# A change to a kernel

A Trainium2 kernel in raw Bass. Each change is traced through the code before it is run; then its result is given, and at the end why.

## The inputs

From the reference program:

~~~python
kernel_name = 'mk_macaron_d2_jaxref_r8_d2c130'
~~~

The reference program's inputs, by name, type and shape:

~~~text
L0_attn_x: float32 [8, 512, 128]
L0_attn_W_in: float32 [400, 128]
L0_attn_conv_w: float32 [384, 4]
L0_attn_conv_b: float32 [384]
L0_attn_A_param: float32 [16]
L0_attn_dt_bias: float32 [16]
L0_attn_W_out: float32 [128, 128]
L0_ffn_w_gate: float32 [8, 128]
L0_ffn_W1: float32 [8, 128, 512]
L0_ffn_b1: float32 [8, 512]
L0_ffn_W2: float32 [8, 512, 128]
L0_ffn_b2: float32 [8, 128]
L1_attn_W_q: float32 [128, 128]
L1_attn_W_k: float32 [128, 128]
L1_attn_W_v: float32 [128, 128]
L1_ffn_wqkv: float32 [2, 128, 1536]
L1_ffn_q_scale: float32 [2, 64]
L1_ffn_k_scale: float32 [2, 64]
L1_ffn_wo: float32 [2, 512, 128]
L1_ffn_ln_g: float32 [2, 128]
L1_ffn_ln_b: float32 [2, 128]
L1_ffn_w1: float32 [2, 128, 682]
L1_ffn_b1: float32 [2, 682]
L1_ffn_w2: float32 [2, 341, 128]
L1_ffn_b2: float32 [2, 128]
~~~

## The kernel

This version passes the check below. Parts that the changes do not touch are left out, as marked.

~~~python
import math
from contextlib import ExitStack
import numpy as np
import concourse.bass as bass
from concourse import mybir
F32 = mybir.dt.float32
F32R = mybir.dt.float32r
BF16 = mybir.dt.bfloat16
ALU = mybir.AluOpType
ACT = mybir.ActivationFunctionType
AX = mybir.AxisListType
P = 128
NB = 8
T = 512
TT = T // P
# ... lines 16 to 26 left out
MC = 3
# ... lines 28 to 31 left out
HALVES = 2
# ... lines 33 to 35 left out
HTILE = 40
NTILE = HALVES * HTILE
RING = 4
# ... lines 39 to 46 left out
SS_SCALE = 65536.0
# ... lines 48 to 52 left out
START = 1
class Phase(ExitStack):
    def __init__(self, nc):
        super().__init__()
        self.nc, self.sems, self.from_zero = nc, [], []
        self.callback(self.clear)
    def sem(self, name):
        self.sems.append(self.nc.alloc_semaphore(name=name))
        return self.sems[-1]
    def zero_sem(self, name):
        self.from_zero.append(self.nc.alloc_semaphore(name=name))
        return self.from_zero[-1]
    def block(self):
        engines = (self.nc.tensor, self.nc.scalar, self.nc.vector, self.nc.gpsimd)
        for i, s in enumerate(self.sems):
            engines[i % len(engines)].sem_inc(s, START)
        self.nc.all_engine_barrier()
        return self.enter_context(self.nc.Block())
    def clear(self):
        if self.sems or self.from_zero:
            self.nc.clear_and_free_semaphores(self.sems + self.from_zero)
            self.nc.all_engine_barrier()
# ... lines 75 to 86 left out
def store_phase(nc, m, out):
    with Phase(nc) as c:
        xout = c.enter_context(nc.sbuf_tensor("out_tokens", [P, NB * TT, P], F32))
        turned = c.sem("out_turned")
        ready = c.sem("out_ready")
        written = c.sem("out_written")
        block = c.enter_context(nc.Block())
        dst = out.rearrange("b (t p) d -> p (b t) d", p=P)
        @block.tensor
        def _(pe):
            for b in range(NB):
                if b >= 2:
                    pe.wait_ge(ready, b - 1)
                for t in range(TT):
                    col = b * T + t * P
                    tr = pe.transpose(m.ps[:, b % 2, t * P:(t + 1) * P], m.x[:, col:col + P], m.ident[:])
                tr.then_inc(turned, 1)
        @block.scalar
        def _(act):
            for b in range(NB):
                act.wait_ge(turned, b + 1)
                act.activation(xout[:, b * TT:(b + 1) * TT, :].rearrange("p t d -> p (t d)"),
                               m.ps[:, b % 2, :], ACT.Copy).then_inc(ready, 1)
        @block.sync
        def _(sp):
            for b in range(NB):
                sp.wait_ge(ready, b + 1)
                sp.dma_start(dst[:, b * TT:(b + 1) * TT, :], xout[:, b * TT:(b + 1) * TT, :]).then_inc(written, 16)
            sp.wait_ge(written, 16 * NB)
class Norm:
    def __init__(self, nc, c, m, name, cb, vb, shift=False, switch=False):
        self.m, self.cb, self.vb, self.shift, self.switch = m, cb, vb, shift, switch
        sb = lambda n: c.enter_context(nc.sbuf_tensor(f"{name}_{n}", [P, T], F32))
        self.xs, self.sq, self.rstd, self.out = sb("xs"), sb("sq"), sb("rstd"), sb("xn")
        sem = lambda n: c.sem(f"{name}_{n}")
# ... lines 122 to 128 left out
    def take(self, eng, n, src, b, after=None):
# ... lines 130 to 135 left out
    def centre(self, pe, n, src=None):
        if src is None:
            pe.wait_ge(self.taken, START + (n + 1) * (1 + self.shift))
        pe.wait_ge(self.normed, START + n)
        pe.matmul(self.m.ps[:, self.cb, :], self.m.center[:], self.xs[:] if src is None else src, start=True,
                  stop=True).then_inc(self.centred, 1)
# ... lines 142 to 145 left out
    def variance(self, pe, n):
        pe.wait_ge(self.squared, START + n + 1)
        pe.wait_ge(self.logged, START + n)
        pe.matmul(self.m.ps[:, self.vb, :], self.m.mean_of[:], self.sq[:], start=True, stop=True).then_inc(self.varied, 1)
    def scale(self, act, n):
# ... lines 151 to 154 left out
        act.activation(self.rstd[:], self.m.ps[:, self.vb, :], ACT.Ln, bias=self.m.eps[:, 0:1]).then_inc(self.logged, 1)
        act.wait_ge(self.logged, START + n + 1)
        act.activation(self.rstd[:], self.rstd[:], ACT.Exp, scale=-0.5).then_inc(self.scaled, 1)
    def norm(self, dve, n, out=None):
        dve.wait_ge(self.scaled, START + n + 1)
        dve.tensor_tensor(self.out[:] if out is None else out, self.m.ps[:, self.cb, :], self.rstd[:],
                          ALU.mult).then_inc(self.normed, 1)
def held(nc, engine, table, lo, n, top):
    return nc.values_load_multi_w_load_instructions(
        table[0:1, bass.ds(lo, n)], engines=(engine,), min_val=0, max_val=top,
# ... lines 165 to 171 stand in the diff
    GROUPS = [(0, 1), (1, NH_SEQ), (NH_SEQ, NB)]
    HALF = GROUPS.index((NH_SEQ, NB))
    AT = [sum((hi - lo) * TT * NE + NE for lo, hi in GROUPS[:i]) for i in range(len(GROUPS))]
    MOST = max(hi - lo for lo, hi in GROUPS) * TT
    group_of = [i for i, (lo, hi) in enumerate(GROUPS) for b in range(lo, hi)]
    first = app == 0
    with Phase(nc) as c:
        name = f"moe{app}"
        sb = lambda n, s, d=F32: c.enter_context(nc.sbuf_tensor(f"{name}_{n}", s, d))
        sem = lambda n: c.sem(f"{name}_{n}")
        xs = sb("xs", [P, RING, GROUP, WIDE])
        goal = sb("goal", [P, NTILE + GROUP], mybir.dt.uint32)
        xh, xl = sb("xh", [P, 2, GROUP, P], F32R), sb("xl", [P, 2, GROUP, P], F32R)
        bench = sb("bench", [P, NB * T])
        pre = bench[:, :2 * T].rearrange("p (i t) -> p i t", i=2)
# ... lines 187 to 189 left out
        x_turned, xh_done, split, up_done, biased = (sem(n) for n in ("x_turned", "xh_done", "split", "up_done", "biased"))
        y_copied, aimed = sem("y_copied"), sem("aimed")
        scattered = [c.zero_sem(f"{name}_scattered{h}") for h in range(HALVES)]
        gelued, g_turned, gh_done, gl_done, down_done, y_done = (
            sem(n) for n in ("gelued", "g_turned", "gh_done", "gl_done", "down_done", "y_done"))
        x_in = [sem(f"x_in{i}") for i in range(RING)]
# ... lines 196 to 215 left out
        tails = sb("tails", [1, HALVES, NE], mybir.dt.int32)
        turned, kept, scored, meaned, squared, logged, deviated = (
            sem(n) for n in ("turned", "kept", "scored", "meaned", "squared", "logged", "deviated"))
# ... lines 219 to 224 stand in the diff
                    for k in range(TOP)]
            raw2 = [xs[:].rearrange("q r t d -> q (r t d)")[:, :NE // 2 * T], sb("raw_w2", [P, NE // 2 * T])[:]]
            raw2 = [t.rearrange("q (e k d) -> q e k d", k=HC, d=P) for t in raw2]
# ... lines 228 to 234 left out
        block = c.block()
# ... lines 236 to 239 left out
        def source(b):
            if first:
                return tokens[:, b * TT:(b + 1) * TT, :]
            return m.ps[:, b % TURNS, :].rearrange("p (t d) -> p t d", d=P)
        @block.tensor
        def _(pe):
            def turn(b):
                if first:
                    pe.wait_ge(tok_in[b], START + 16)
                    if b >= TURNS:
                        pe.wait_ge(kept, START + b - TURNS + 1)
                elif b >= TURNS:
                    pe.wait_ge(normed, START + b - TURNS + 1)
                for t in range(TT):
                    col = b * T + t * P
                    tr = pe.transpose(m.ps[:, b % TURNS, t * P:(t + 1) * P], tokens[:, b * TT + t, :] if first else m.x[:, col:col + P],
                                      m.ident[:])
                tr.then_inc(turned, 1)
            def score(b):
# ... lines 259 to 261 left out
                if i >= len(LB):
                    pe.wait_ge(peeled, START + i - len(LB) + 1)
# ... lines 264 to 268 left out
            def ranks(i):
# ... lines 270 to 272 left out
                if i >= len(PB):
                    pe.wait_ge(indexed, START + i - len(PB) + 1)
# ... lines 275 to 281 left out
            def turn_x(i, k):
                pe.wait_ge(x_in[k % RING], START + 16 * GROUP * (i + k // RING + 1))
                pe.wait_ge(split, START + RING * i + k)
                for t in range(GROUP):
                    tr = pe.transpose(m.ps[:, XB, t * P:(t + 1) * P], xs[:, k % RING, t, :P], m.ident[:])
                tr.then_inc(x_turned, 1)
            def up(i, q, e):
                if q % GROUP == 0:
                    pe.wait_ge(split, START + RING * i + q // GROUP + 1)
                pe.wait_ge(biased, START + ROUND * i + q - 1)
# ... lines 292 to 296 left out
            def turn_g(i, q):
                pe.wait_ge(gelued, START + ROUND * i + q + 1)
                pe.wait_ge(gl_done, START + ROUND * i + q - 1)
                for k in range(HC):
                    tr = pe.transpose(m.ps[:, GB[q % 2], k * P:(k + 1) * P], g[:, q % 2, k, :], m.ident[:])
                tr.then_inc(g_turned, 1)
            def down(i, q, e):
                pe.wait_ge(gl_done, START + ROUND * i + q + 1)
# ... lines 305 to 322 left out
            if first:
                pe.wait_ge(gate_in, START + 32)
                pe.matmul(m.ps[:, CB, :NE], m.center[:], w.gate[:], start=True, stop=True).then_inc(gate_done, 1)
# ... lines 326 to 352 left out
            with pe.Fori(0, NR - 1) as b:
                round_of(b + 1)
            es = held(nc, mybir.EngineType.PE, route.owner, NTILE, GROUP, NE - 1)
            turn_g(NR - 1, ROUND - 2)
            down(NR - 1, ROUND - 3, es[GROUP - 3])
# ... lines 358 to 363 stand in the diff
                if not first:
                    return
                act.wait_ge(turned, START + b + 1)
                act.activation(m.x[:, b * T:(b + 1) * T], m.ps[:, b % TURNS, :], ACT.Copy).then_inc(kept, 1)
            def deviations(b):
                act.wait_ge(meaned, START + b + 1)
                for t in range(TT):
                    at = b * TT + t
                    sq = act.activation(squares[b % NH_SEQ][:, t, :], source(b)[:, t, :], ACT.Square, bias=nmean[:, at:at + 1],
                                        accum_out=spread[:, at:at + 1])
                sq.then_inc(squared, 1)
            def scales(i):
                at = by_tile(*GROUPS[i])
                act.wait_ge(squared, START + GROUPS[i][1])
                act.activation(spread_log[:, at], spread[:, at], ACT.Ln, bias=m.eps[:, 0:1], scale=1.0 / P).then_inc(logged, 1)
                act.wait_ge(logged, START + i + 1)
                act.activation(rstd[:, at], spread_log[:, at], ACT.Exp, scale=-0.5).then_inc(deviated, 1)
# ... lines 381 to 383 left out
            def double(b):
                act.wait_ge(normed, START + b + 1)
                act.activation(route.xt[:, 1, b, :, :P], route.xt[:, 0, b, :, :P], ACT.Copy).then_inc(doubled, 1)
            def weight_uppers():
                for i, e in enumerate(parts):
                    act.wait_ge(w1_in[i], START + 16)
                    act.activation(w.w1h[:, e, :], raw1_of(e), ACT.Copy).then_inc(hi_done, 1)
                    act.wait_ge(w2_in[i], START + 16 * PART)
                    act.activation(w.w2[:, e, :, 0, :], raw2_of(e), ACT.Copy).then_inc(hi_done, 1)
# ... lines 393 to 402 left out
            if first:
                act.wait_ge(gate_done, START + 1)
                act.activation(w.gate_c[:], m.ps[:, CB, :NE], ACT.Copy).then_inc(gate_kept, 1)
# ... lines 406 to 429 left out
            def keep_x(i, k):
                act.wait_ge(x_turned, START + RING * i + k + 1)
                act.activation(xh[:, k % 2, :, :].rearrange("p t d -> p (t d)"), m.ps[:, XB, :], ACT.Copy).then_inc(xh_done, 1)
            def gelu(i, q):
                act.wait_ge(biased, START + ROUND * i + q + 1)
                act.wait_ge(g_turned, START + ROUND * i + q - 1)
                act.activation(g[:, q % 2, :, :].rearrange("p k d -> p (k d)"), pre[:, q % 2, :], ACT.Gelu).then_inc(gelued, 1)
            def upper(i, q):
                act.wait_ge(g_turned, START + ROUND * i + q + 1)
                act.wait_ge(down_done, START + ROUND * i + q - 1)
                act.activation(gh[:, q % 2, :, :].rearrange("p k d -> p (k d)"), m.ps[:, GB[q % 2], :],
                               ACT.Copy).then_inc(gh_done, 1)
# ... lines 442 to 450 left out
            round_of(0, first=True)
            with act.Fori(0, NR - 1) as b:
# ... lines 453 to 458 stand in the diff
            def step(ins_, wait=True):
                ins_.then_inc(chain, 1)
# ... lines 461 to 463 left out
            def means(b):
# ... lines 465 to 467 left out
                else:
                    dve.wait_ge(turned, START + b + 1)
                step(dve.tensor_reduce(sums[:, at], source(b), AX.X, ALU.add))
                dve.tensor_scalar(nmean[:, at], sums[:, at], -1.0 / P, None, ALU.mult).then_inc(meaned, 1)
            def gates(i):
# ... lines 473 to 477 left out
                step(dve.tensor_tensor(z, m.ps[:, LB[i % len(LB)], lo * TT * NE:hi * TT * NE].rearrange("p (t e) -> p t e", e=NE),
# ... lines 479 to 624 left out
            def keep_x(i, k):
                dve.wait_ge(xh_done, START + RING * i + k + 1)
                dve.tensor_copy(goal[:, bass.ds(ROUND * i + GROUP * k, GROUP)], xs[:, k % RING, :, P]).then_inc(aimed, 1)
                dve.tensor_tensor(xl[:, k % 2, :, :].rearrange("p t d -> p (t d)"), m.ps[:, XB, :],
                                  xh[:, k % 2, :, :].rearrange("p t d -> p (t d)"), ALU.subtract).then_inc(split, 1)
            def bias(i, q, e):
                dve.wait_ge(up_done, START + ROUND * i + q + 1)
                dve.wait_ge(gelued, START + ROUND * i + q - 1)
                dve.tensor_tensor(pre[:, q % 2, :], m.ps[:, UB[q % 2], :], w.b1[:, bass.ds(e * T, T)], ALU.add).then_inc(biased, 1)
            def lower(i, q):
                dve.wait_ge(gh_done, START + ROUND * i + q + 1)
                dve.tensor_tensor(gl[:, q % 2, :, :].rearrange("p k d -> p (k d)"), m.ps[:, GB[q % 2], :],
                                  gh[:, q % 2, :, :].rearrange("p k d -> p (k d)"), ALU.subtract).then_inc(gl_done, 1)
# ... lines 638 to 644 left out
            def round_of(i, first=False):
                es = held(nc, mybir.EngineType.DVE, route.owner, ROUND * i, ROUND + GROUP, NE - 1)
                for q in range(ROUND):
                    if q >= 4 or not first:
                        keep_y(*((i, q - 4) if q >= 4 else (i - 1, ROUND + q - 4)), es[q])
                    bias(i, q, es[q + GROUP])
# ... lines 651 to 657 left out
            with dve.Fori(0, NR - 2) as b:
                round_of(b + 2)
            es = held(nc, mybir.EngineType.DVE, route.owner, NTILE, GROUP, NE - 1)
            keep_y(NR - 1, ROUND - 4, es[0])
            lower(NR - 1, ROUND - 2)
            keep_y(NR - 1, ROUND - 3, es[1])
# ... lines 664 to 669 stand in the diff
                pool.indirect_dma_start(
                    x_sorted[:, :], bass.IndirectOffsetOnAxis(ap=route.index[:, n, k, t:t + 1], axis=0),
                    route.xt[:, k, n, t, :], None).then_inc(scattered[n // NH_SEQ], 16)
# ... lines 673 to 678 left out
            for i, (lo, hi) in enumerate(GROUPS[:HALF]):
# ... lines 680 to 705 left out
        def _(sp):
            def load(n, at):
                if n == HTILE // GROUP:
                    sp.wait_ge(scattered[1], 16 * TOP * TT * (NB - NH_SEQ))
                    sp.wait_ge(m.tail_out[1], 16 * NE * (app + 1))
                if n >= RING:
                    sp.wait_ge(x_turned, START + n - RING + 1)
                    sp.wait_ge(aimed, START + n - RING + 1)
                for t in range(GROUP):
                    sp.dma_start(xs[:, n % RING, t, :], x_sorted[bass.ds(at[t], P), :]).then_inc(x_in[n % RING], 16)
            def rows_of(n):
                return held(nc, mybir.EngineType.SP, route.rows, GROUP * (n + 1), GROUP, ROWS - P)
            def results(h):
                for i in range(ROUND):
                    sp.wait_ge(y_out[i], 16 * len(range(i, HTILE * (h + 1), ROUND)))
                for n in range(h * NH_SEQ, (h + 1) * NH_SEQ):
                    sp.dma_start(route.yg[:, n, :, :, :].rearrange("q k t d -> q (k t) d"),
                                 y_tokens[n * TOP * T:(n + 1) * TOP * T, :].rearrange("(s p) d -> p s d", p=P)).then_inc(m.y_in[n], 16)
            LAST = NTILE // GROUP
            if first:
                sp.dma_start(m.ident[:], consts["ident"]).then_inc(ident_in, 16)
                for b in range(NB):
                    sp.dma_start(tokens[:, b * TT:(b + 1) * TT, :], x_in_hbm[b].rearrange("(t p) d -> p t d", p=P)).then_inc(tok_in[b], 16)
                for i, e in enumerate(parts):
# ... lines 730 to 748 left out
            sp.wait_ge(m.tail_out[0], 16 * NE * (app + 1))
            for n in range(LAST + RING):
                load(n, rows_of(n))
            results(0)
# ... lines 753 to 796 stand in the diff
    route.index, route.share = sb("index", [P, NB, TOP, TT], mybir.dt.uint32), sb("share", [P, NB, TOP, TT])
    route.owner, route.rows = sb("owner", [1, NTAB + GROUP], mybir.dt.int32), sb("rows", [1, NTAB + GROUP], mybir.dt.int32)
    route.pool = sb("pool", [P, PAIRS // P * WIDE])
    route.yg = route.pool[:, :PAIRS].rearrange("q (n k t d) -> q n k t d", n=NB, k=TOP, d=P)
    route.xt = route.pool[:].rearrange("q (k n t d) -> q k n t d", k=TOP, n=NB, d=WIDE)
    return route
def moe_weights(nc, c):
    w = Mem()
    sb = lambda n, s, d=F32: c.enter_context(nc.sbuf_tensor(n, s, d))
# ... lines 806 to 810 left out
def ssm_phase(nc, m, ins, route):
    with Phase(nc) as c:
        sb = lambda n, s, d=F32: c.enter_context(nc.sbuf_tensor(f"ssm_{n}", s, d))
        sem = lambda n: c.sem(f"ssm_{n}")
# ... lines 815 to 817 left out
        XB = [4, 5]
# ... lines 819 to 840 left out
        rn_ready, yb_done, out_done, x_done, y_kept = sem("rn_ready"), sem("yb_done"), sem("out_done"), sem("x_done"), sem("y_kept")
        rnormed, raw_done, cx_done, cum_done = sem("rnormed"), sem("raw_done"), sem("cx_done"), sem("cum_done")
        block = c.block()
# ... lines 844 to 848 left out
        def _(sp):
            for t, n in LOADS:
                sp.dma_start(t[:], ins[n]).then_inc(ins_in, 16)
            sp.wait_ge(zeroed, START + 1)
            sp.dma_start(w_dt[:, P - NH:P], ins["ssm_w_dt"]).then_inc(ins_in, 16)
            for t, n in LATE_LOADS:
                sp.dma_start(t[:], ins[n]).then_inc(late_in, 16)
        ALL_IN = 16 * (len(LOADS) + 1)
        @block.gpsimd
        def _(pool):
            pool.memset(w_dt[:], 0.0).then_inc(zeroed, 1)
            pool.memset(raw[:, :, 0:3], 0.0).then_inc(zeroed, 1)
        @block.tensor
        def _(pe):
# ... lines 863 to 898 left out
            for b in range(NB + 1):
# ... lines 900 to 903 left out
                if b > 0:
                    pe.wait_ge(yb_done, START + b)
                    if b > 2:
                        pe.wait_ge(x_done, START + b - 2)
                    pe.matmul(m.ps[:, 2 + b % 2, :], w_out[:], yb[:, (b - 1) % 2, :], start=True, stop=True).then_inc(out_done, 1)
        @block.scalar
        def _(act):
            def softplus(i):
                act.wait_ge(absd, START + 2 - i)
                act.activation(ez[:, i, :], az[:, i, :], ACT.Exp, scale=-1.0).then_inc(exped, 1)
                act.wait_ge(exped, START + 2 - i)
                act.activation(lz[:, i, :], ez[:, i, :], ACT.Ln, bias=1.0).then_inc(logged, 1)
            def decays(i):
                act.wait_ge(cum_done, START + 2 - i)
                act.activation(fall[:, i, :], cum[:, i, :], ACT.Exp, scale=-1.0).then_inc(curves, 1)
                act.activation(grow[:, i, :], cum[:, i, :], ACT.Exp).then_inc(curves, 1)
            act.preload_act_table_set(EXP_LN)
            for b in range(NB):
                ln.square(act, b)
                ln.scale(act, b)
                if b == 0:
                    act.wait_ge(conved, START + 3)
                    act.wait_ge(zeroed, START + 2)
                    for k in range(3):
                        act.activation(raw[:, k, 3:], m.ps[:, CONV + k, :], ACT.Copy).then_inc(raw_done, 1)
# ... lines 929 to 935 left out
        def _(dve):
# ... lines 937 to 1003 left out
            for b in range(NB + 1):
# ... lines 1005 to 1009 left out
                if b > 0:
                    dve.wait_ge(out_done, START + b)
                    xb = m.x[:, (b - 1) * T:b * T]
                    dve.tensor_tensor(xb, m.ps[:, 2 + b % 2, :], xb, ALU.add).then_inc(x_done, 1)
EXP_LN = "natural_log_exp_and_others"
GELU = "gelu_and_others"
def entry_phase(nc, m, app):
    with Phase(nc) as c:
        WAYS = 4
        lns = [Norm(nc, c, m, f"entry{app}_{i}", 2 * i, 2 * i + 1) for i in range(WAYS)]
        block = c.block()
        @block.tensor
        def _(pe):
            for b in range(NB + 2):
                if b < NB:
                    lns[b % WAYS].centre(pe, b // WAYS, m.x[:, b * T:(b + 1) * T])
                if b >= 2:
                    lns[(b - 2) % WAYS].variance(pe, (b - 2) // WAYS)
        @block.scalar
        def _(act):
            act.preload_act_table_set(EXP_LN)
            for b in range(NB + 2):
                if b < NB:
                    lns[b % WAYS].square(act, b // WAYS)
                if b >= 2:
                    lns[(b - 2) % WAYS].scale(act, (b - 2) // WAYS)
        @block.vector
        def _(dve):
            for b in range(NB):
                lns[b % WAYS].norm(dve, b // WAYS, m.u[:, b * T:(b + 1) * T])
def gated_weights(nc, c, m):
    ws = []
    sb = lambda n, s, d=F32: c.enter_context(nc.sbuf_tensor(n, s, d))
    m.both_bf, m.masks = sb("both_bf", [P, P], BF16), sb("masks_bf", [P, 2, T], BF16)
    m.tiny, m.unscale = sb("tiny", [P, 1]), sb("unscale", [P, 2])
    for l in range(2):
# ... lines 1046 to 1048 left out
        w.w1h, w.w1l = sb(f"w1_h{l}", [P, 2 * HID], F32R), sb(f"w1_l{l}", [P, 2 * HID], F32R)
        w.w2 = sb(f"w2_{l}", [P, MC, P])
        w.bias, w.b2 = sb(f"w1_bias{l}", [P, 2 * MC]), sb(f"b2_{l}", [P, 1])
# ... lines 1052 to 1068 stand in the diff
        block = c.block()
        REST = 16 * (3 + 2 * 4)
        @block.sync
        def _(sp):
            for l in range(2):
                sp.dma_start(raws[:, l, :], ins["L1_ffn_wqkv"][l]).then_inc(raw_in[l], 16)
                sp.dma_start(raw1s[:, l, :], ins["L1_ffn_w1"][l]).then_inc(raw_in[l], 16)
            for l, w in enumerate(ws):
# ... lines 1077 to 1082 stand in the diff
        def _(pool):
            def weights(l):
                w, raw, raw1 = ws[l], raws[:, l, :], raw1s[:, l, :]
                pool.wait_ge(raw_in[l], START + 32)
                pairs = [(raw, w.h[:].rearrange("p k t -> p (k t)"), w.l[:].rearrange("p k t -> p (k t)"))]
                done = split_weights(pool, pairs, steps[l], START)
                pool.wait_ge(rest_in, START + REST)
                pool.tensor_tensor(w.tables[:], w.tables[:], scales[:, l, :, :].unsqueeze(1).to_broadcast([P, TT, 4, DH]),
                                  ALU.mult).then_inc(steps[l], 1)
                pool.wait_ge(biased, START + l + 1)
                pool.tensor_scalar(raw1, raw1, lnw[:, l, 0:1], None, ALU.mult).then_inc(steps[l], 1)
                pool.wait_ge(steps[l], done + 2)
                split_weights(pool, [(raw1, w.w1h[:], w.w1l[:])], steps[l], done + 2)
            weights(1)
            pool.wait_ge(extras_in, START + 16)
# ... lines 1098 to 1119 stand in the diff
                pairs = [(raw, w.h[:].rearrange("p k t -> p (k t)"), w.l[:].rearrange("p k t -> p (k t)"))]
                done = split_weights(dve, pairs, steps[l], START)
                dve.wait_ge(rest_in, START + REST)
                dve.tensor_tensor(w.tables[:], w.tables[:], scales[:, l, :, :].unsqueeze(1).to_broadcast([P, TT, 4, DH]),
                                  ALU.mult).then_inc(steps[l], 1)
                dve.wait_ge(biased, START + l + 1)
                dve.tensor_scalar(raw1, raw1, lnw[:, l, 0:1], None, ALU.mult).then_inc(steps[l], 1)
# ... lines 1127 to 1133 stand in the diff
            dve.memset(m.unscale[:, 0:1], 8 * math.log(2.0) + math.log(8.0))
            dve.memset(m.unscale[:, 1:2], 8 * math.log(2.0))
            dve.memset(m.u[:, NB * T:], 0.0)
            for k in range(2):
# ... lines 1138 to 1155 stand in the diff
                pe.wait_ge(rest_in, START + REST)
                pe.wait_ge(cleared, START + 1)
                pe.wait_ge(raw_in[l], START + 32)
                for i in range(2 * MC):
                    lo = (i // MC) * HID + (i % MC) * MW
                    n = min(MW, HID - (i % MC) * MW)
# ... lines 1162 to 1184 stand in the diff
            act.dma_start(lnw[:], ins["ln_w"]).then_inc(rest_in, 16)
            act.dma_start(b1[:], ins["b1_gated"]).then_inc(rest_in, 16)
            for w in ws:
                act.dma_start(w.tables[:], ins["rotary"]).then_inc(rest_in, 16)
            act.dma_start(raw_masks[:], ins["masks"]).then_inc(extras_in, 16)
            act.preload_act_table_set(EXP_LN)
            for n in range(1, NB + 2):
                if n <= NB:
                    lns[(n - 1) % WAYS].square(act, (n - 1) // WAYS)
                if n >= 2:
                    lns[(n - 2) % WAYS].scale(act, (n - 2) // WAYS)
def macaron_phase(nc, m, app, ws, route):
    A, K, S, O, V, F, G = 0, 1, 2, 4, 5, 6, 7
# ... lines 1198 to 1205 left out
    with Phase(nc) as c:
        name = f"mac{app}"
        sb = lambda n, s, d=F32: c.enter_context(nc.sbuf_tensor(f"{name}_{n}", s, d))
        sem = lambda n: c.sem(f"{name}_{n}")
# ... lines 1210 to 1212 left out
        turned = spare[:, :4 * T].rearrange("q (i k t) -> q i k t", i=2, k=2)
# ... lines 1214 to 1226 left out
        taken, hi_done, split = sem("taken"), sem("hi_done"), sem("split")
# ... lines 1228 to 1239 left out
        up_done, gelued, gated, down_done, f_added, x_done = (
            sem("up_done"), sem("gelued"), sem("gated"), sem("down_done"), sem("f_added"), sem("x_done"))
        block = c.block()
# ... lines 1243 to 1246 left out
        def _(pe):
            def project(k, j, t, lay, which):
# ... lines 1249 to 1259 left out
                if which == 1 and t % 2 == 0:
                    pe.wait_ge(split, START + 2 * j + t // 2 + 1)
# ... lines 1262 to 1266 left out
            def turn_qk(k, t):
# ... lines 1268 to 1272 left out
                for which, kept, done in ((1, kt_kept, k_turned), (0, qt_kept, q_turned)):
                    if not live(k + 1):
                        pe.wait_ge(kept, START + k)
                    for p in range(HP):
                        tr = pe.transpose(m.ps[:, A + which, p * P:(p + 1) * P], qkn[:, t % 2, which, p * P:(p + 1) * P], m.ident[:])
                    tr.then_inc(done, 1)
# ... lines 1279 to 1304 left out
            def turn_probs(n, r):
# ... lines 1306 to 1308 left out
                for p in range(HP):
                    tr = pe.transpose(m.ps[:, S + r, p * P:(p + 1) * P], probs[:, r, p, :], m.ident[:])
                tr.then_inc(pt_done[r], 1)
# ... lines 1312 to 1334 left out
            def centre(j):
                if not there(j):
                    return
                pe.wait_ge(f_taken, START + 2 * (j + 1))
                if there(j - 1):
                    pe.wait_ge(gated, START + MC * (j - 1) + 2)
                pe.matmul(m.ps[:, F, :], m.center[:], fs[:], start=True, stop=True).then_inc(f_centred, 1)
            def variance(j):
                if not there(j):
                    return
                pe.wait_ge(f_squared, START + j + 1)
                pe.wait_ge(gated, START + MC * j)
                pe.matmul(m.ps[:, G, :], m.mean_of[:], fq[:], start=True, stop=True).then_inc(f_varied, 1)
# ... lines 1348 to 1407 left out
        def _(act):
# ... lines 1409 to 1414 left out
            def scale(k):
# ... lines 1416 to 1419 left out
                act.activation(rn[:], ss[:], ACT.Ln, bias=m.tiny[:, 0:1], scale=SS_SCALE).then_inc(ss_logged, 1)
                act.wait_ge(ss_logged, START + k + 1)
                act.activation(rn[:], rn[:], ACT.Exp, scale=-0.5, bias=m.unscale[:, 1:2]).then_inc(rn_done, 1)
            def keep_v(k, j, t):
# ... lines 1424 to 1430 left out
                act.activation(v[:, t, :, :].rearrange("q h d -> q (h d)"), m.ps[:, V, :], ACT.Copy).then_inc(v_kept, 1)
            def keep_kt(k, t):
# ... lines 1433 to 1437 left out
                act.activation(kt[:, :, WIN + t * P:WIN + (t + 1) * P], m.ps[:, K, :].rearrange("q (p k) -> q p k", k=P),
                               ACT.Copy).then_inc(kt_kept, 1)
            def exps(k, r):
# ... lines 1441 to 1444 left out
                for p in range(HP):
                    e = act.activation(probs[:, r, p, :], m.ps[:, S + r, p * P:(p + 1) * P], ACT.Exp,
                                       bias=nmax[:, r, p:p + 1], accum_out=psum[:, r, p:p + 1])
# ... lines 1448 to 1471 left out
            def gelu(j, lay, i):
# ... lines 1473 to 1477 left out
                act.activation(gate[:width[i], i, :], m.ps[:width[i], (F, G, V)[i], :], ACT.Gelu,
                               bias=w.bias[:width[i], MC + i:MC + i + 1]).then_inc(gelued, 1)
# ... lines 1480 to 1645 left out
        def _(pool):
# ... lines 1647 to 1688 left out
            def add(k):
                if not live(k):
                    return
                pool.wait_ge(rotated, START + k + 1)
                pool.wait_ge(normed, START + k)
                pool.tensor_tensor(sums[:], turned[:, 0, :, :], turned[:, 1, :, :], ALU.add).then_inc(added, 1)
            def norm(k, t):
                if not live(k):
                    return
                pool.wait_ge(clipped, START + k + 1)
                pool.wait_ge(added, START + k + 1)
                if live(k - 2):
                    pool.wait_ge(q_turned, START + k - 1)
                    pool.wait_ge(k_turned, START + k - 1)
                pool.tensor_tensor(qkn[:, t % 2, :, :].rearrange("q k (h d) -> q k h d", d=DH),
                                   sums[:].rearrange("q k (h d) -> q k h d", d=DH),
                                   rc[:].unsqueeze(3).to_broadcast([P, 2, NHD, DH]), ALU.mult).then_inc(normed, 1)
            def share(k, r):
# ... lines 1707 to 1717 left out
            def item(i, lay=None):
                for t in range(NT):
# ... lines 1720 to 1734 left out
                    if t == 0 and there(i - 1):
                        settle(n)
                        if there(i + 1):
                            pool.wait_ge(split, START + 2 * (i + 1) + 1)
# ... lines 1739 to 1761 left out
        def _(sp):
            def even(j, t):
                k = j * NT + t
                sp.wait_ge(v_kept, START + k + 1)
                sp.wait_ge(pv_done, PV_BASE + k - NT + 1)
                if t > 0:
                    sp.dma_start(v_even[:P // 2, t, :, :], v[P // 2:, t - 1, :, :]).then_inc(v_copied[t], 16)
                sp.dma_start(v_even[P // 2:, t, :, :], v[:P // 2, t, :, :]).then_inc(v_copied[t], 16)
            sp.wait_ge(zeroed, START + 2)
            with sp.Fori(0, NI) as j:
                for t in range(NT):
                    even(j, t)
            for t in range(NT):
                sp.wait_ge(v_copied[t], START + V_MOVES[t] * NI)
def global_phase(nc, m, ins):
    with Phase(nc) as c:
        sb = lambda n, s, d=F32: c.enter_context(nc.sbuf_tensor(f"glob_{n}", s, d))
        sem = lambda n: c.sem(f"glob_{n}")
# ... lines 1780 to 1786 left out
        w_in, steps, hi_done, split, projected = sem("w_in"), sem("steps"), sem("hi_done"), sem("split"), sem("projected")
        squared, v_kept, ss_done, ss_logged, rn_done = sem("squared"), sem("v_kept"), sem("ss_done"), sem("ss_logged"), sem("rn_done")
        k_scaled, q_scaled, feated, x_done = sem("k_scaled"), sem("q_scaled"), sem("feated"), sem("x_done")
        block = c.block()
        Q, K, V, SS = 2, 3, 4, 5
        @block.sync
        def _(sp):
            sp.dma_start(raw[:], ins["qkv_global"]).then_inc(w_in, 16)
        @block.gpsimd
        def _(pool):
            ln.take(pool, 0, m.x, 0)
            ln.take(pool, 1, m.x, 1)
            with pool.Fori(0, NB) as b:
                ln.take(pool, b + 2, m.x, b + 2)
        @block.tensor
        def _(pe):
            ln.centre(pe, 0)
            ln.variance(pe, 0)
            ln.centre(pe, 1)
            with pe.Fori(0, NB) as b:
                ln.variance(pe, b + 1)
                pe.wait_ge(split, START + b + 1)
                for k in (1, 0, 2):
                    if k == Q - 2:
                        pe.wait_ge(q_scaled, START + b)
                    if k == K - 2:
                        pe.wait_ge(k_scaled, START + b)
                    if k == V - 2:
                        pe.wait_ge(v_kept, START + b)
                    mm3(pe, m.ps[:, Q + k, :], (wh[:, k, :], wl[:, k, :]), (xh[:], xl[:])).then_inc(projected, 1)
                for i in (1, 0):
                    pe.wait_ge(squared, START + 2 * b + 2 - i)
                    pe.wait_ge(ss_logged, START + 2 * b)
                    pe.matmul(m.ps[:, SS + i, :], ones[:], squares[:, i, :], start=True, stop=True).then_inc(ss_done, 1)
                ln.centre(pe, b + 2)
        @block.scalar
        def _(act):
            act.preload_act_table_set(EXP_LN)
            ln.square(act, 0)
            ln.scale(act, 0)
            ln.square(act, 1)
            with act.Fori(0, NB) as b:
                ln.scale(act, b + 1)
                for i in (1, 0):
                    act.wait_ge(projected, START + 3 * b + 2 - i)
                    act.wait_ge(ss_done, START + 2 * b)
                    act.activation(squares[:, i, :], m.ps[:, Q + i, :], ACT.Square).then_inc(squared, 1)
                act.wait_ge(projected, START + 3 * b + 3)
                act.wait_ge(feated, START + b)
                act.activation(v[:], m.ps[:, V, :], ACT.Copy).then_inc(v_kept, 1)
                for i in (1, 0):
                    act.wait_ge(ss_done, START + 2 * b + 2 - i)
                    act.wait_ge(k_scaled, START + b)
                    act.wait_ge(q_scaled, START + b)
                    act.activation(rn[:, i, :], m.ps[:, SS + i, :], ACT.Ln, bias=m.tiny[:, 0:1],
                                   scale=SS_SCALE).then_inc(ss_logged, 1)
                    act.wait_ge(ss_logged, START + 2 * b + 2 - i)
                    act.activation(rn[:, i, :], rn[:, i, :], ACT.Exp, scale=-0.5,
                                   bias=m.unscale[:, 1:2]).then_inc(rn_done, 1)
                ln.square(act, b + 2)
        @block.vector
        def _(dve):
            def halves(n):
# ... lines 1850 to 1853 left out
                dve.tensor_tensor(xl[:], ln.out[:], xh[:], ALU.subtract).then_inc(split, 1)
# ... lines 1855 to 1859 left out
            with dve.Fori(0, NB) as b:
                dve.wait_ge(split, START + b + 1)
# ... lines 1862 to 1870 left out
                dve.wait_ge(x_done, START + b)
# ... lines 1872 to 1876 left out
                dve.scalar_tensor_tensor(out=seq(m.x, b), in0=qn[:], scalar=feat[:, 0:1], in1=seq(m.x, b),
                                         op0=ALU.mult, op1=ALU.add).then_inc(x_done, 1)
IDENT = np.eye(P, dtype=np.float32)
def constants():
# ... lines 1881 to 1889 left out
    k["before"] = np.tile((e[None, :] < e[:, None]).astype(np.float32), (P, 1, 1))
# ... lines 1891 to 1915 left out
    scale = (base[None, :] ** power[:, None]).astype(f32)
    cos, sin = np.cos(freqs), np.sin(freqs)
    tab = []
    for sc, by in ((scale, f32(8.0)), (1.0 / scale, f32(1.0))):
# ... lines 1920 to 1923 left out
def build(nc, ins, out):
    with ExitStack() as c:
        m = Mem()
        sb = lambda n, s, d=F32: c.enter_context(nc.sbuf_tensor(n, s, d))
        m.x = sb("x", [P, (NB + 2) * T])
        m.ident, m.center, m.mean_of = sb("ident", [P, P]), sb("center", [P, P]), sb("mean_of", [P, P])
        m.eps, m.before = sb("eps", [P, 1]), sb("before", [P, NE, NE])
        m.ps = c.enter_context(nc.psum_tensor("banks", [P, 8, T], F32))
# ... lines 1932 to 1937 left out
        route = moe_route(nc, c)
        far = c.enter_context(Phase(nc))
        m.tail_out, m.y_in = [far.zero_sem(f"tail_out{h}") for h in range(HALVES)], [far.zero_sem(f"y_in{n}") for n in range(NB)]
# ... lines 1941 to 1953 stand in the diff
            macaron_phase(nc, m, 1, ws, route)
        store_phase(nc, m, out)
# ... lines 1956 to 1985 left out
USED = ["L0_attn_x", "L0_ffn_W1", "L0_ffn_W2", "gate_t", "b1_flat", "b2_flat", "before", "base0", "steps", "ids", "order", "low", "ident", "center",
# ... lines 1987 to 1989 left out
def kernel(**inputs):
# ... lines 1991 to 1996 left out
    ins = {n: nc.dram_tensor(f"in_{n}", a[n].shape, mybir.dt.from_np(a[n].dtype), kind="ExternalInput").ap() for n in USED}
# ... lines 1998 to 2001 left out
~~~

## The check

Each version is built for the chip and then run in the instruction-level simulator with its race detector on. The run must end, and the outputs must be finite and agree with the reference within bounds. A version can fail by a data race, a semaphore race, a deadlock, NaN or inf, wrong values, a read of memory that it has not written, or a refusal by the build. The simulator fills memory that was never written with NaN and refuses most reads of bytes that still belong to an earlier tile.

## Change 1, to the kernel above

~~~diff
--- before.py
+++ after.py
@@ -165,7 +165,7 @@
         skip_runtime_bounds_check_because="the table is made of counts that the shapes bound")[1]
 def moe_phase(nc, m, app, w, route, x_sorted, y_tokens, x_in_hbm, consts):
     XB, UB, GB, YB = 0, [1, 2], [3, 4], [5, 6]
-    TURNS, LB, PB, CB = 4, (4, 7), (5, 6), 6
+    TURNS, LB, PB, CB, BACK = 4, (4, 7), (5, 6), 6, (7, 0)
     ROUND = RING * GROUP
     NR = NTILE // ROUND
     PART = 2
@@ -219,6 +219,8 @@
         peeled, exped, selected, ranked, indexed, normed, doubled = (
             sem(n) for n in ("peeled", "exped", "selected", "ranked", "indexed", "normed", "doubled"))
         tailed, tabled, marked, chain = sem("tailed"), sem("tabled"), sem("marked"), sem("chain")
+        acc = pre.rearrange("p i (t d) -> p i t d", d=P)
+        first_done, summed, back, x_done = sem("first_done"), sem("summed"), sem("back"), sem("x_done")
         if first:
             tokens = bench[:].rearrange("p (s d) -> p s d", d=P)
             raw1 = [route.xt[:, k, NH_SEQ:, :, :].rearrange("q n t d -> q (n t d)")[:, :NE // 2 * T].rearrange("q (e t) -> q e t", t=T)
@@ -358,6 +360,14 @@
             turn_g(NR - 1, ROUND - 1)
             down(NR - 1, ROUND - 2, es[GROUP - 2])
             down(NR - 1, ROUND - 1, es[GROUP - 1])
+            pe.wait_ge(split, START + RING * NR + 1)
+            for n in range(NB):
+                pe.wait_ge(summed, START + n + 1)
+                if n >= len(BACK):
+                    pe.wait_ge(x_done, START + n - len(BACK) + 1)
+                for t in range(TT):
+                    tr = pe.transpose(m.ps[:, BACK[n % 2], t * P:(t + 1) * P], acc[:, n % 2, t, :], m.ident[:])
+                tr.then_inc(back, 1)
         @block.scalar
         def _(act):
             def keep(b):
@@ -453,6 +463,14 @@
                 round_of(b + 1)
             upper(NR - 1, ROUND - 2)
             upper(NR - 1, ROUND - 1)
+            act.wait_ge(gl_done, START + NTILE)
+            for n in range(NB):
+                act.wait_ge(m.y_in[n], 16 * (app + 1))
+                if n >= 2:
+                    act.wait_ge(back, START + n - 1)
+                for t in range(TT):
+                    fd = act.activation(acc[:, n % 2, t, :], route.yg[:, n, 0, t, :], ACT.Copy, scale=route.share[:, n, 0, t:t + 1])
+                fd.then_inc(first_done, 1)
         @block.vector
         def _(dve):
             count = [0]
@@ -664,6 +682,20 @@
             lower(NR - 1, ROUND - 1)
             keep_y(NR - 1, ROUND - 2, es[2])
             keep_y(NR - 1, ROUND - 1, es[3])
+            def add(n):
+                dve.wait_ge(back, START + n + 1)
+                xb = m.x[:, n * T:(n + 1) * T]
+                dve.tensor_tensor(xb, m.ps[:, BACK[n % 2], :], xb, ALU.add).then_inc(x_done, 1)
+            for n in range(NB):
+                dve.wait_ge(m.y_in[n], 16 * (app + 1))
+                dve.wait_ge(first_done, START + n + 1)
+                for t in range(TT):
+                    sm = dve.scalar_tensor_tensor(out=acc[:, n % 2, t, :], in0=route.yg[:, n, 1, t, :], scalar=route.share[:, n, 1, t:t + 1],
+                                                  in1=acc[:, n % 2, t, :], op0=ALU.mult, op1=ALU.add)
+                sm.then_inc(summed, 1)
+                if n >= 1:
+                    add(n - 1)
+            add(NB - 1)
         @block.gpsimd
         def _(pool):
             def send_x(n, k, t):
@@ -753,44 +785,6 @@
             results(1)
             for k in range(RING):
                 sp.wait_ge(x_in[k], START + 16 * GROUP * (NTILE // ROUND + 1))
-def combine_phase(nc, m, app, route):
-    with Phase(nc) as c:
-        name = f"moe{app}c"
-        sb = lambda n, s: c.enter_context(nc.sbuf_tensor(f"{name}_{n}", s, F32))
-        sem = lambda n: c.sem(f"{name}_{n}")
-        acc = sb("acc", [P, 2, TT, P])
-        first_done, summed, turned, x_done = sem("first_done"), sem("summed"), sem("turned"), sem("x_done")
-        block = c.block()
-        @block.vector
-        def _(dve):
-            def add(n):
-                dve.wait_ge(turned, START + n + 1)
-                xb = m.x[:, n * T:(n + 1) * T]
-                dve.tensor_tensor(xb, m.ps[:, n % 2, :], xb, ALU.add).then_inc(x_done, 1)
-            for n in range(NB):
-                dve.wait_ge(m.y_in[n], 16 * (app + 1))
-                if n >= 2:
-                    dve.wait_ge(turned, START + n - 1)
-                for t in range(TT):
-                    dve.tensor_scalar(acc[:, n % 2, t, :], route.yg[:, n, 0, t, :], route.share[:, n, 0, t:t + 1], None,
-                                      ALU.mult).then_inc(first_done, 1)
-                for t in range(TT):
-                    dve.wait_ge(first_done, START + TT * n + t + 1)
-                    dve.scalar_tensor_tensor(out=acc[:, n % 2, t, :], in0=route.yg[:, n, 1, t, :],
-                                             scalar=route.share[:, n, 1, t:t + 1], in1=acc[:, n % 2, t, :], op0=ALU.mult,
-                                             op1=ALU.add).then_inc(summed, 1)
-                if n >= 1:
-                    add(n - 1)
-            add(NB - 1)
-        @block.tensor
-        def _(pe):
-            for n in range(NB):
-                pe.wait_ge(summed, START + TT * (n + 1))
-                if n >= 2:
-                    pe.wait_ge(x_done, START + n - 1)
-                for t in range(TT):
-                    tr = pe.transpose(m.ps[:, n % 2, t * P:(t + 1) * P], acc[:, n % 2, t, :], m.ident[:])
-                tr.then_inc(turned, 1)
 def moe_route(nc, c):
     route = Mem()
     sb = lambda n, s, d=F32: c.enter_context(nc.sbuf_tensor(f"route_{n}", s, d))
@@ -1052,17 +1046,15 @@
         w.tables = sb(f"tables{l}", [P, TT, 4, DH])
         ws.append(w)
     return ws
-def last_combine_phase(nc, m, app, route, ws, ins):
+def gated_setup_phase(nc, m, ws, ins):
     WAYS, WB = 2, 7
     with Phase(nc) as c:
         sb = lambda n, s, d=F32: c.enter_context(nc.sbuf_tensor(f"last_{n}", s, d))
         sem = lambda n: c.sem(f"last_{n}")
         lns = [Norm(nc, c, m, f"last_ln{i}", 2 + 2 * i, 3 + 2 * i) for i in range(WAYS)]
-        acc = sb("acc", [P, 2, TT, P])
         raws, raw1s = sb("raw_qkv", [P, 2, 3 * T]), sb("raw_gated_w1", [P, 2, 2 * HID])
         raw_masks = sb("raw_masks", [P, 2, T])
         scales, lnw, b1 = sb("qk_scales", [P, 2, 4, DH]), sb("ln_w", [P, 2, 2]), sb("b1_raw", [P, 2, 2 * MC])
-        first_done, summed, turned, x_done = sem("first_done"), sem("summed"), sem("turned"), sem("x_done")
         raw_in = [sem(f"raw_in{l}") for l in range(2)]
         rest_in, rest2_in, extras_in = sem("rest_in"), sem("rest2_in"), sem("extras_in")
         biased, steps, cleared = sem("biased"), [sem(f"steps{l}") for l in range(2)], sem("cleared")
@@ -1077,6 +1069,7 @@
                 sp.dma_start(w.wo[:], ins["L1_ffn_wo"][l].rearrange("(j p) d -> p j d", p=P)).then_inc(rest_in, 16)
                 sp.dma_start(w.w2[:MW, 0:2, :], ins["L1_ffn_w2"][l][0:2 * MW, :].rearrange("(j p) d -> p j d", p=MW)).then_inc(rest_in, 16)
                 sp.dma_start(w.w2[:HID - 2 * MW, 2, :], ins["L1_ffn_w2"][l][2 * MW:HID, :]).then_inc(rest_in, 16)
+            for l, w in enumerate(ws):
                 sp.dma_start(w.b2[:], ins["b2_gated"][l]).then_inc(rest2_in, 16)
             sp.wait_ge(rest2_in, START + 32)
         @block.gpsimd
@@ -1098,22 +1091,6 @@
             pool.tensor_copy(m.masks[:], raw_masks[:])
         @block.vector
         def _(dve):
-            def combine(n):
-                dve.wait_ge(m.y_in[n], 16 * (app + 1))
-                if n >= 2:
-                    dve.wait_ge(turned, START + n - 1)
-                for t in range(TT):
-                    dve.tensor_scalar(acc[:, n % 2, t, :], route.yg[:, n, 0, t, :], route.share[:, n, 0, t:t + 1], None,
-                                      ALU.mult).then_inc(first_done, 1)
-                for t in range(TT):
-                    dve.wait_ge(first_done, START + TT * n + t + 1)
-                    dve.scalar_tensor_tensor(out=acc[:, n % 2, t, :], in0=route.yg[:, n, 1, t, :],
-                                             scalar=route.share[:, n, 1, t:t + 1], in1=acc[:, n % 2, t, :], op0=ALU.mult,
-                                             op1=ALU.add).then_inc(summed, 1)
-            def add(n):
-                dve.wait_ge(turned, START + n + 1)
-                xb = m.x[:, n * T:(n + 1) * T]
-                dve.tensor_tensor(xb, m.ps[:, n % 2, :], xb, ALU.add).then_inc(x_done, 1)
             def weights(l):
                 w, raw, raw1 = ws[l], raws[:, l, :], raw1s[:, l, :]
                 dve.wait_ge(raw_in[l], START + 32)
@@ -1127,7 +1104,7 @@
                 dve.wait_ge(steps[l], done + 2)
                 split_weights(dve, [(raw1, w.w1h[:], w.w1l[:])], steps[l], done + 2)
             def bias(l):
-                dve.wait_ge(biased, START + l + 1)
+                dve.wait_ge(biased, START + 2)
                 dve.tensor_tensor(ws[l].bias[:], m.ps[:, WB, l * 2 * MC:(l + 1) * 2 * MC], b1[:, l, :], ALU.add)
             dve.memset(m.ps[:, WB, :4 * MC], 0.0).then_inc(cleared, 1)
             dve.memset(m.tiny[:], 2.0 ** -64)
@@ -1138,18 +1115,11 @@
                 for r in range(2):
                     rows = slice(r * WIN, (r + 1) * WIN)
                     dve.tensor_copy(m.both_bf[rows, k * WIN:(k + 1) * WIN], m.ident[rows, rows])
-            for n in range(NB + 3):
-                if n < NB:
-                    combine(n)
-                if 1 <= n <= NB:
-                    add(n - 1)
-                if n >= 3:
-                    b = n - 3
-                    lns[b % WAYS].norm(dve, b // WAYS, m.u[:, b * T:(b + 1) * T])
-                if n == NB:
-                    bias(0)
-                    bias(1)
-                    weights(0)
+            for b in range(NB):
+                lns[b % WAYS].norm(dve, b // WAYS, m.u[:, b * T:(b + 1) * T])
+            bias(0)
+            bias(1)
+            weights(0)
         @block.tensor
         def _(pe):
             def bias(l):
@@ -1162,23 +1132,13 @@
                     at = l * 2 * MC + i
                     mm = pe.matmul(m.ps[:n, WB, at:at + 1], raw1s[:, l, lo:lo + n], lnw[:, l, 1:2], start=True, stop=True)
                 mm.then_inc(biased, 1)
-            for n in range(NB + 2):
+            for n in range(NB + 1):
                 if n < NB:
-                    pe.wait_ge(summed, START + TT * (n + 1))
-                    if n >= 2:
-                        pe.wait_ge(x_done, START + n - 1)
-                    for t in range(TT):
-                        tr = pe.transpose(m.ps[:, n % 2, t * P:(t + 1) * P], acc[:, n % 2, t, :], m.ident[:])
-                    tr.then_inc(turned, 1)
-                if n == 6:
-                    bias(0)
-                    bias(1)
-                if 1 <= n <= NB:
-                    b = n - 1
-                    pe.wait_ge(x_done, START + n)
-                    lns[b % WAYS].centre(pe, b // WAYS, m.x[:, b * T:(b + 1) * T])
-                if n >= 2:
-                    lns[(n - 2) % WAYS].variance(pe, (n - 2) // WAYS)
+                    lns[n % WAYS].centre(pe, n // WAYS, m.x[:, n * T:(n + 1) * T])
+                if n >= 1:
+                    lns[(n - 1) % WAYS].variance(pe, (n - 1) // WAYS)
+            bias(0)
+            bias(1)
         @block.scalar
         def _(act):
             act.dma_start(scales[:], ins["qk_scales"]).then_inc(rest_in, 16)
@@ -1941,13 +1901,12 @@
         with ExitStack() as moe:
             w = moe_weights(nc, moe)
             moe_phase(nc, m, 0, w, route, x_sorted.ap(), y_tokens.ap(), ins["L0_attn_x"], ins)
-            combine_phase(nc, m, 0, route)
             ssm_phase(nc, m, ins, route)
             moe_phase(nc, m, 1, w, route, x_sorted.ap(), y_tokens.ap(), None, ins)
         with ExitStack() as gated:
             m.u = gated.enter_context(nc.sbuf_tensor("u", [P, (NB + 2) * T], F32))
             ws = gated_weights(nc, gated, m)
-            last_combine_phase(nc, m, 1, route, ws, ins)
+            gated_setup_phase(nc, m, ws, ins)
             macaron_phase(nc, m, 0, ws, route)
             global_phase(nc, m, ins)
             entry_phase(nc, m, 1)
~~~

### Trace

1. The hunks in order.
- `BACK = (7, 0)`: two PSUM banks added in `moe_phase`.
- `acc` is a view of `pre`, that is of `bench[:, :2*T]`. Four semaphores: `first_done`, `summed`, `back`, `x_done`.
- PE tail: a wait on `split`, then 8 groups of 4 transposes of `acc` into banks 7 and 0.
- ACT tail: a wait on `gl_done`, then 32 scaled copies from `route.yg` into `acc`.
- DVE tail: 32 `scalar_tensor_tensor` into `acc`, and `add(n)` into `m.x`.
- `combine_phase` is removed.
- `last_combine_phase` becomes `gated_setup_phase`: its `acc` and four semaphores go, the `b2` DMAs move to a second loop, `bias(l)` waits for `START + 2`, and the DVE and PE loops are rewritten.
- `build` drops one call and renames another.

2. Constants. `es[3]` and `es[GROUP - 1]` close the same kind of tail, and `ROUND + q - 4` pairs with `ROUND + GROUP`, so GROUP is 4. RING is 4, so ROUND is 16, NTILE 80, NR 5.

3. Can `pe.wait_ge(split, START + RING * NR + 1)`, 21 over START, ever be met? The calls of `keep_x` are left out, but the size of `goal` tells: `goal` is `[P, NTILE + GROUP]`, and `keep_x` writes GROUP columns at `ROUND * i + GROUP * k`. Width 84 holds 21 writes, so the first tile group of a sixth round is prefetched. SP loads 24 groups, enough to feed it. The printed evidence agrees with 21; the calls themselves are not visible.

4. Is bank 0 free at that point? Bank 0 is XB. `turn_x` writes it, ACT's `keep_x` reads it and increments `xh_done`, and DVE's `keep_x` waits for `xh_done`, reads it and increments `split`. The 21st `split` therefore follows both readers, so no bank collision remains on bank 0.

5. Bank 7. In the round loop the banks are 0, 1-2, 3-4 and 5-6. Bank 7 belongs to `LB`, the gate scores, whose printed reader is DVE's `gates`. That sits far earlier on DVE's in-order queue than the 21st `split`. PE's new write is behind it.

6. Is `pre` dead when ACT writes `acc`? `bias` (DVE) writes `pre`, and ACT's `gelu` reads it. The tail waits for `gl_done` at START+80. `down(4, 15)` uses the same value, 16*4+15+1 = 80, and the printed `lower(NR - 1, ROUND - 1)` supplies the last one. `lower` waits for `gh_done`, ACT's `upper` for `g_turned`, and `turn_g` for `gelued`. So every `gelu` read has completed, and before it the matching `bias` write. The buffer is free.

7. The data read by ACT and DVE. SP's `results` writes `yg[:, n]` and increments `m.y_in[n]` by 16. Both engines wait for 16*(app+1): 16 in app 0, 32 in app 1. One DMA per n and app feeds each semaphore, so no mixed increments can meet the wait; the DMA notes of the Trainium skill require the full 16 and this has it. `results` needs `y_out`, and so the pool's scatters and `keep_y`; on DVE all `keep_y` calls stand before the new tail, so SP is not waiting on the new code. The writer of `route.share` is left out, but it belongs to the gate stage, before the rounds.

8. The new loop by hand.
- n=0: ACT writes slot 0, `first_done` +1. DVE waits for 1, sums, `summed` +1. PE transposes into bank 7, `back` +1.
- n=1: ACT writes slot 1. DVE sums, then `add(0)` waits for `back` 1, reads bank 7, `x_done` +1. PE waits for `summed` 2 and writes bank 0.
- n=2: ACT waits for `back` 1, so slot 0 is read out. DVE waits for `first_done` 3. PE waits for `summed` 3 and `x_done` 1, so bank 7 is read out.
- n=7: ACT waits for `back` 6 (group 5, slot 1). PE waits for `x_done` 6, given by `add(5)` at DVE n=6. DVE does sum 7, `add(6)`, then `add(7)` on `back` 8.
Every wait points to earlier work, so there is no cycle.

9. Only the last of four instructions increments in each group. Does it cover the first three? The skill's PSUM page calls the ScalarE and VectorE queues strict FIFO, and says matmuls complete in program order. The four DVE sums touch disjoint t columns, and none reads its neighbour's output. `add(n-1)` after sum n reads PSUM and `m.x`, not `acc`.

10. Operand rules. ACT Copy takes `scale` as a `[P, 1]` share column; the skill's ScalarE page lets scale be a per-partition pointer, and says copy is filler in every table set, so the Gelu set does no harm. `scalar_tensor_tensor` has SBUF inputs all starting at partition 0. `add` has one PSUM input. The view `"p i (t d) -> p i t d"` splits 512 into 4 by 128. All are legal shapes.

11. `m.x` in app 0: ACT's `keep` writes it at the start. DVE's `add` is behind `back`, behind the 21st `split`, behind later ACT work. In app 1, `ssm_phase` wrote it in an earlier phase. After the phase, `ssm_phase` and the gated setup read it in a new block, past the `Phase.clear` barrier. The semaphores are made before `c.block()`, so they receive START.

12. Gated setup, waits of removed blocks. PE used to wait for `x_done` before `centre`; `m.x` is now final before the phase. PE: centre(0); centre(1), variance(0); centre(2) on `lns[0]` waits for `normed` +1. ACT: square(0); square(1), scale(0). DVE norm(0) follows scale(0) and frees centre(2). At n=8 PE does only variance(7); ACT's n=9 does scale(7); DVE norm(7) ends. The printed waits complete.

13. PE biases now come after the norms. Does anything feeding the norms need `biased`? Pool's `weights(1)` waits for `biased` 2, but the norms use no Pool work here. DVE `bias(0)` comes after all norms and waits for both increments, so it does not read bank 7 while PE writes the second layer's columns. `cleared` is incremented before the norms. `weights(0)` waits for 1, already met. No cycle results.

14. DMA counts. REST is 16*11 = 176: scales, lnw, b1, two tables, three loads per layer shown from SP make 11. `rest2_in` gets two `b2` loads, 32. Moving them to a second loop changes issue order only. SBUF shrinks: one `acc` gone in each removed combine.

15. Forecast. No fault is found in printed lines. The riskiest access is PE's write of bank 0 and ACT's reuse of `pre`; `pe.wait_ge(split, START + RING * NR + 1)` and `act.wait_ge(gl_done, START + NTILE)` close them. The residual doubt is the unseen `keep_x` calls, whose count `goal` supports. The version is expected to pass.

Verdict before the run: it passes the check (chance of passing: 87 in 100).

### Result

The version passed the check. It also gave the right result on a Trainium2 chip.

## Why change 1 passed

A near version failed with a data race:

~~~text
PsumBankConflict: PSUM bank conflict (core 0): DVE READ(banks) and the earlier PE WRITE(banks) both use PSUM bank 7, partitions 0-31, and nothing orders them: the earlier instruction is PE instruction #2977 and engine DVE is only synchronized with PE instructions through #2971.
Prior Instruction I-12208 :  PE Matmult out=[dt.float32@banks_set+3595:[[4096, 113], [1, 1]]] in=[dt.float32@last_ln_w_set+3:[[4, 128], [1, 1]], dt.float32@last_raw_gated_w1_set+1251:[[1364, 128], [1, 113]]] start_tensor_calc=True stop_tensor_calc=True tile_size=(128, 128) tile_position=(0, 0)  update:S[last_biased]++1
[cut]
~~~

From that version to this one:

~~~diff
--- before.py
+++ after.py
@@ -1105,5 +1105,5 @@
                 split_weights(dve, [(raw1, w.w1h[:], w.w1l[:])], steps[l], done + 2)
             def bias(l):
-                dve.wait_ge(biased, START + l + 1)
+                dve.wait_ge(biased, START + 2)
                 dve.tensor_tensor(ws[l].bias[:], m.ps[:, WB, l * 2 * MC:(l + 1) * 2 * MC], b1[:, l, :], ALU.add)
             dve.memset(m.ps[:, WB, :4 * MC], 0.0).then_inc(cleared, 1)
~~~

The likeliest place to break is bank 7 in `gated_setup_phase`. PE runs `bias(0)` and then `bias(1)` with no wait on DVE's read between them, both writing columns of `m.ps[:, WB, ...]` with WB 7, while DVE's `bias(0)` reads that bank. `dve.wait_ge(biased, START + 2)` holds DVE until the last matmuls of both layers have completed.

The near version waited for `START + l + 1`, so `bias(0)` could start after the first increment. Its message names PE #2977 writing at 3595: 3595 - 7*512 = 11 = 1*6 + 5, the last matmul of `bias(1)`. DVE was synchronized only through #2971, six earlier, which fits the end of `bias(0)`. The DVE read is likely that of `bias(0)`; its line is cut.

The old line was safe in the old kernel. There PE did both biases at `n == 6`, and DVE's `add(7)` waited for `turned` from the transposes of n=7, which follow them on PE, before `bias(0)`. The change removes that wait and moves the biases to PE's end. The rule is in the message and on the skill's PSUM page: two engines may not use one bank and quadrant at once, even at different columns. The page says the chip raises an error for it; no chip run of the near version is shown.

The trace in hindsight. Step 13 decided it: DVE `bias(0)` "waits for both increments, so it does not read bank 7 while PE writes the second layer's columns". It did not list the removed `turned` wait that used to give this order. Step 15 ranked bank 0 and `pre` as riskier, while the near run broke at bank 7. Step 3's 21 `split` increments rested on the left-out `keep_x` calls and were inferred from `goal`'s 84 columns; the pass settles that the wait is met. Step 5 rested on left-out `gates` calls and step 7 on the unseen writer of `route.share`; the simulator run found no fault at either, and the chip run gave the right result.

To carry over. When a change removes a block and moves PE writes to the end of a stream, check whether a removed wait had ordered another engine's read of the same PSUM bank, and count increments for the whole bank, not for the columns read.
